# A change to a kernel

A Trainium2 kernel in raw Bass. Each change is traced through the code before it is run; then its result is given, and at the end why.

## The inputs

From the reference program:

~~~python
kernel_name = 'mk_adj_preln_d2_adj_512_1dd73d'
~~~

The reference program's inputs, by name, type and shape:

~~~text
x: float32 [128, 128, 512]
adj: float32 [128, 128, 128]
L0_gnn_W: float32 [8, 512, 64]
L0_gnn_b: float32 [8, 64]
L0_gnn_a_self: float32 [8, 64]
L0_gnn_a_neigh: float32 [8, 64]
L1_gnn_W1: float32 [1024, 512]
L1_gnn_b1: float32 [1024]
L1_gnn_gamma: float32 [1024]
L1_gnn_beta: float32 [1024]
L1_gnn_W2: float32 [512, 1024]
L1_gnn_b2: float32 [512]
~~~

## The kernel

This version passes the check below. Parts that the changes do not touch are left out, as marked.

~~~python
import concourse.bass as bass
from concourse import mybir
from contextlib import ExitStack
F32 = mybir.dt.float32
F32R = mybir.dt.float32r
ALU = mybir.AluOpType
ACT = mybir.ActivationFunctionType
X = mybir.AxisListType.X
P = 128
AHEAD = 5
UNROLL = 4
EPS = 1e-5
SLOPE = 0.2
ABSENT = -float(2 ** 36)
TINY = 1e-30
class Graph:
    def __init__(self, base, loop=None):
        self.base, self.loop = base, loop
    def plus(self, n):
        return Graph(self.base + n, self.loop)
    def within(self, total):
        return self.loop is not None or 0 <= self.base < total
    def slot(self, ring):
        return self.base % ring
    def has(self, back):
        return self.loop is not None or self.base >= back
    def count(self, back=0, per=1):
        n = (self.base + 1 - back) * per
        return n if self.loop is None else self.loop * (UNROLL * per) + n
    def uses(self, ring, per):
        n = (self.base // ring + 1) * per
        return n if self.loop is None else self.loop * (UNROLL // ring * per) + n
def turns(eng, turn, total, before={}):
    loops = (total - AHEAD - 3) // UNROLL
    for t in range(-AHEAD, 2):
        if t in before:
            before[t]()
        turn(Graph(t))
    with eng.Fori(0, loops) as k:
        for u in range(2, UNROLL + 2):
            turn(Graph(u, k))
    for t in range(2 + loops * UNROLL, total + 2):
        turn(Graph(t))
def gnn_two_layers(nc, x, xT, adj2, W0T, b0, a_self, a_neigh, W1T, b1, gammaT, betaT, W2T, b2, out):
    NG, N, D = x.shape
    HEADS = a_self.shape[0]
    UN = D // HEADS
    DH = W1T.shape[1]
    DC, HC = D // P, DH // P
    HALF = 512
    HH = HEADS // 2
    CB = HC // 2
    UE = UN + 1
    D2 = D // 2
    EW = 2 * HEADS
    SELF = HEADS + 2
    ROWS = HEADS + 1
    ctx = ExitStack()
    with ctx:
        def sb(name, shape, dt=F32):
            return ctx.enter_context(nc.sbuf_tensor(name, shape, dt))
        def sem(name):
            return ctx.enter_context(nc.semaphore(name))
        W0_hi, W0_lo = (sb(n, [P, DC, 2, D2 + EW], F32R) for n in ("W0_hi", "W0_lo"))
# ... lines 65 to 86 left out
        G = sb("G", [P, 4, N + 2])
# ... lines 88 to 108 left out
        att = sb("att", [P, HEADS, N])
        att_low = sb("att_low", [P, HEADS, N])
        neg_max = sb("neg_max", [P, HEADS])
        attT = sb("attT", [P, HEADS, N])
        rden = sb("rden", [P, HEADS])
        x1 = sb("x1", [P, 2, D])
# ... lines 115 to 124 left out
        def bank(name, n=1):
            return ctx.enter_context(nc.psum_tensor(name, [P, n * HALF], F32))
        p_w1a = bank("p_w1a")
# ... lines 128 to 136 left out
        s_in = [sem(f"s_in{i}") for i in range(4)]
        s_xT = [sem(f"s_xT{i}") for i in range(2)]
        s_out = [sem(f"s_out{i}") for i in range(2)]
        s_vectors, s_small = sem("s_vectors"), sem("s_small")
        s_raw = [sem(f"s_raw{i}") for i in range(5)]
        k_ones, k_ident = sem("k_ones"), sem("k_ident")
        k_prod_self, k_prod_neigh, k_pulled, k_wa_hi, k_wa_lo, k_e_pad = (sem("k_" + n) for n in ("prod_self", "prod_neigh", "pulled", "wa_hi", "wa_lo", "e_pad"))
        k_hi, k_lo0, k_lo1, k_lo2 = sem("k_hi"), sem("k_lo0"), sem("k_lo1"), sem("k_lo2")
        k_sums, k_sums_sb, k_mean, k_mean_sb, k_cent = sem("k_sums"), sem("k_sums_sb"), sem("k_mean"), sem("k_mean_sb"), sem("k_cent")
        s_stats0, s_mv0, s_ve0, s_rs0, s_xc = (sem("s_" + n) for n in ("stats0", "mv0", "ve0", "rs0", "xc"))
        s_h0_hi, s_h0_lo, s_feats, s_feats_sb = (sem("s_" + n) for n in ("h0_hi", "h0_lo", "feats", "feats_sb"))
        s_e_blk, s_es_low, s_eT, s_en_out, s_en_bc, s_u = (sem("s_" + n) for n in ("e_blk", "es_low", "eT", "en_out", "en_bc", "u"))
        s_mask, s_max, s_neg_s, s_neg_m, s_shifts, s_att = (sem("s_" + n) for n in ("mask", "max", "neg_s", "neg_m", "shifts", "att"))
# ... lines 150 to 156 left out
        en_rows = nc.dram_tensor("en_rows", [ROWS, N], F32, kind="Internal").ap()
        r_blocks = nc.dram_tensor("r_blocks", [P, DH], F32, kind="Internal").ap()
        block = ctx.enter_context(nc.Block())
        W0v, W1v, W2v = (w.rearrange("(c p) n -> p c n", p=P) for w in (W0T, W1T, W2T))
        PIECES = [
# ... lines 162 to 166 left out
        ]
        def piece(n):
            return raw[:, n % 4, :].rearrange("p (c n) -> p c n", c=4)
        def as_laid(n):
            return piece(n) if n else raw[:, 0, :].rearrange("p (c b n) -> p c b n", c=4, b=2)
        SMALL = 5
        a_bc = h
        wa_raw = x1[:, 0, 0:2 * DC * HEADS].rearrange("p (a c n) -> p a c n", a=2, c=DC)
        prod_self = att[:, :, :].rearrange("p h n -> p (h n)")
        prod_neigh = [attT[:, :, :].rearrange("p h n -> p (h n)")[:, 0:D], attT[:, :, :].rearrange("p h n -> p (h n)")[:, D:2 * D],
                      u[:, 1, 0:HH, :].rearrange("p h n -> p (h n)"), u[:, 1, HH:HEADS, :].rearrange("p h n -> p (h n)")]
        sums_sb, mean_sb = z, raw[:, 2, 0:D]
        @block.sync
        def _(sp):
            def nth(g):
                return g.base if g.loop is None else g.loop * UNROLL + g.base
            def load_x(g):
                sp.dma_start(x_in[:, g.slot(4), :], x[bass.ds(nth(g), 1), :, :].rearrange("a p d -> p (a d)")).then_inc(s_in[g.slot(4)], 16)
            def load_adj(g):
                if g.has(4):
                    sp.wait_ge(s_inc, g.count(4))
                    sp.wait_ge(s_mask, g.count(4))
                    sp.wait_ge(s_row, g.count(4))
                sp.dma_start(adj_in[:, g.slot(4), :, :], adj2[bass.ds(nth(g), 1), :, :, :].rearrange("a p t n -> p (a t) n")).then_inc(s_in[g.slot(4)], 16)
            def load(g):
                load_x(g)
                load_adj(g)
            def load_xT(g):
                if g.has(2):
                    sp.wait_ge(s_xc, g.count(2))
                sp.dma_start(xT_in[:, g.slot(2), :, :],
                             xT[bass.ds(nth(g), 1), :, :, :].rearrange("a p c n -> p (a c) n")).then_inc(s_xT[g.slot(2)], 16)
            def load_piece(n):
                if n == 4:
                    sp.wait_ge(k_prod_self, DC)
                    sp.wait_ge(k_prod_neigh, DC)
                    sp.wait_ge(k_lo0, 1)
                sp.dma_start(piece(n), PIECES[n][0]).then_inc(s_raw[n], 16)
            def bc(v, n):
                return v.rearrange("(a n) -> a n", a=1).broadcast_to([P, n])
            load(Graph(0))
            load_xT(Graph(0))
            load_piece(0)
            sp.dma_start(a_bc[:, 0, :], bc(a_self.rearrange("h u -> (h u)"), D)).then_inc(s_vectors, 16)
            sp.dma_start(a_bc[:, 1, :], bc(a_neigh.rearrange("h u -> (h u)"), D)).then_inc(s_vectors, 16)
            load(Graph(1))
            load_xT(Graph(1))
            def turn(t):
                g = t.plus(4)
                if g.within(NG) and (g.loop is not None or g.base >= 2):
                    load_xT(g)
                if t.plus(5).within(NG) and (t.loop is not None or t.base >= -1):
                    load_adj(t.plus(5))
                if g.within(NG + 2):
                    sp.wait_ge(s_eT, g.count())
                    for q in range(4):
                        sp.dma_start(en_rows[:, 32 * q:32 * (q + 1)], eT[32 * q:32 * q + ROWS, :]).then_inc(s_en_out, 16)
                    sp.wait_ge(s_en_out, g.count(per=64))
                    sp.dma_start(u[:, g.slot(2), :, :].rearrange("p h n -> p (h n)"),
                                 en_rows.rearrange("(a h) n -> a (h n)", a=1).broadcast_to([P, ROWS * N])).then_inc(s_en_bc, 16)
                g = t.plus(-2)
                if g.within(NG):
                    sp.wait_ge(s_y_sb, g.count())
                    sp.dma_start(out[bass.ds(nth(g), 1), :, :].rearrange("a p d -> p (a d)"), y[:, g.slot(2), :]).then_inc(s_out[g.slot(2)], 16)
                g = t
                if g.within(NG):
                    sp.wait_ge(s_rB, g.count())
                    sp.dma_start(r_blocks[:, :], rB).then_inc(s_rB_out, 16)
                    sp.wait_ge(s_rB_out, g.count(per=16))
                    for c in range(4):
                        sp.dma_start(rT[32 * c:32 * (c + 1), :].rearrange("a (k q b) -> a k q b", q=4, b=32),
                                     r_blocks.rearrange("(q a) (k c b) -> c a k q b", q=4, c=4, b=32)[c]).then_inc(s_rT, 16)
            def setup_rest():
                sp.dma_start(b0_bc[:, :], bc(b0.rearrange("h u -> (h u)"), D)).then_inc(s_small, 16)
                load(Graph(2))
                sp.dma_start(gamma_beta[:, 0, :], gammaT).then_inc(s_small, 16)
                sp.dma_start(gamma_beta[:, 1, :], betaT).then_inc(s_small, 16)
                load_piece(1)
                load_piece(2)
                load(Graph(3))
                sp.dma_start(b1_bc[:, :], bc(b1, DH)).then_inc(s_small, 16)
                sp.dma_start(b2_bc[:, :], bc(b2, D)).then_inc(s_small, 16)
                load_piece(3)
            def setup_last():
                load_piece(4)
            turns(sp, turn, NG, {-3: setup_rest, -2: setup_last})
            for i in range(2):
                sp.wait_ge(s_out[i], 16 * (NG // 2))
        @block.gpsimd
        def _(pool):
            nc.gpsimd.memset(ident[:, :], 0.0).then_inc(k_ones, 1)
            nc.gpsimd.memset(ones[:, :], 1.0).then_inc(k_ones, 1)
            nc.gpsimd.memset(halfpow[:, :], -0.5).then_inc(k_ones, 1)
            nc.gpsimd.memset(eps[:, :], EPS).then_inc(k_ones, 1)
            nc.gpsimd.memset(neg_one[:, :], -1.0).then_inc(k_ones, 1)
            nc.gpsimd.memset(absent[:, :], ABSENT).then_inc(k_ones, 1)
            nc.gpsimd.memset(G[:, 3, N:N + 2], 1.0).then_inc(k_ones, 1)
            nc.gpsimd.memset(feats[:, :, :, UN:UE], 1.0).then_inc(k_ones, 1)
            pool.wait_ge(k_ones, 8)
            nc.gpsimd.affine_select(out=ident[:, :], in_=ident[:, :], compare_op=ALU.not_equal, fill=1.0,
                                    base=0, pattern=[[-1, P]], channel_multiplier=1).then_inc(k_ident, 1)
            def split_rest(n, his, lo):
                pool.wait_ge(k_hi, his)
                nc.gpsimd.tensor_tensor(PIECES[n][2], as_laid(n), PIECES[n][1], ALU.subtract).then_inc(lo, 1)
            def setup_w0():
                pool.wait_ge(s_raw[0], 16)
                pool.wait_ge(s_vectors, 32)
                for c in range(DC):
                    nc.gpsimd.tensor_tensor(prod_neigh[c], piece(0)[:, c, :], a_bc[:, 1, :], ALU.mult).then_inc(k_prod_neigh, 1)
                split_rest(0, 1, k_lo0)
            def setup_w2():
                for n in (3, 4):
                    split_rest(n, n + 1, k_lo2)
            def rstd(g, mv, ve, rs, s_mv, s_ve, s_rs):
                pool.wait_ge(s_mv, g.count())
                nc.gpsimd.tensor_tensor(ve[:, :], mv[:, 1:2], eps[:, :], ALU.add).then_inc(s_ve, 1)
                pool.wait_ge(s_ve, g.count())
                nc.gpsimd.tensor_tensor(rs, ve[:, :], halfpow[:, :], ALU.pow).then_inc(s_rs, 1)
            def turn(t):
                g = t.plus(2)
                if g.within(NG):
                    pool.wait_ge(s_mask, g.count())
                    pool.wait_ge(s_en_bc, g.plus(2).count(per=16))
                    nc.gpsimd.tensor_tensor(u[:, g.slot(2), 0:HEADS, :], u[:, g.slot(2), 0:HEADS, :],
                                            mask[:, :].unsqueeze(1).broadcast_to([P, HEADS, N]), ALU.add).then_inc(s_u, 1)
                g = t.plus(4)
                if g.within(NG):
# ... lines 294 to 297 left out
                    nc.gpsimd.tensor_tensor(xc[:, :, :], xT_in[:, g.slot(2), :, :],
                                            u[:, g.slot(2), HEADS, :].unsqueeze(1).broadcast_to([P, DC, N]),
                                            ALU.subtract).then_inc(s_xc, 1)
                g = t
                if g.within(NG):
                    if g.has(2):
                        pool.wait_ge(s_z, g.count(2))
                    pool.wait_ge(s_ve2, g.count())
                    nc.gpsimd.tensor_tensor(rs2[:, g.slot(2):g.slot(2) + 1], ve2[:, :], halfpow[:, :], ALU.pow).then_inc(s_rs2, 1)
                    s, s4 = g.slot(2), g.slot(4)
                    if g.plus(2).within(NG):
                        pool.wait_ge(s_shifts, g.plus(2).count())
                    pool.wait_ge(s_hs, g.count())
                    pool.wait_ge(s_x1, g.count())
                    nc.gpsimd.tensor_tensor(rest[s4], x1[:, s, :], rest[s4], ALU.add).then_inc(s_xh, 1)
                    if g.base == 0:
                        pool.wait_ge(s_small, SMALL * 16)
                    pool.wait_ge(s_xh, g.count())
                    nc.gpsimd.tensor_tensor(rest[s4], rest[s4], b2_bc[:, :], ALU.add).then_inc(s_rest, 1)
                g = t.plus(1)
                if g.within(NG):
# ... lines 319 to 321 left out
                    pool.wait_ge(s_ve1, g.count())
                    nc.gpsimd.tensor_tensor(rs1[:, :], ve1[:, :], halfpow[:, :], ALU.pow).then_inc(s_rs1, 1)
                g = t.plus(2)
                if g.within(NG):
# ... lines 326 to 328 left out
                    nc.gpsimd.tensor_tensor(beT[:, 0:N], inc[:, g.slot(2), 1, :],
                                            inv[:, g.plus(-1).slot(4), 1:2].broadcast_to([P, N]), ALU.mult).then_inc(s_beT, 1)
                    nc.gpsimd.tensor_copy(beT[:, N:N + 1], adj_in[:, g.slot(4), 1, 0:1]).then_inc(s_row, 1)
                g = t.plus(-1)
                if g.within(NG):
# ... lines 334 to 336 left out
                    nc.gpsimd.tensor_tensor(G_lo[:, :], G[:, g.slot(4), 0:N], G_hi[:, :],
                                            ALU.subtract).then_inc(s_G_lo, 1)
                    pool.wait_ge(s_z_hi, g.count())
                    nc.gpsimd.tensor_tensor(z_lo[:, :], z[:, :], z_hi[:, :], ALU.subtract).then_inc(s_z_lo, 1)
                g = t.plus(5)
                if g.within(NG):
                    if g.has(1):
                        pool.wait_ge(s_rs0, g.count(1))
                    if g.has(4):
                        pool.wait_ge(s_feats_sb, g.count(4, per=2))
                        pool.wait_ge(s_es_low, g.count(4))
                    rstd(g, mv0, ve0, rs0[:, g.slot(4):g.slot(4) + 1], s_mv0, s_ve0, s_rs0)
            turns(pool, turn, NG, {-3: setup_w0, 0: setup_w2})
        @block.scalar
        def _(act):
            def rounded(n):
                act.wait_ge(s_raw[n], 16)
                if n >= 3:
                    act.wait_ge(k_cent, n - 2)
                nc.scalar.activation(PIECES[n][1], as_laid(n), ACT.Copy).then_inc(k_hi, 1)
            def copy_sums():
                act.wait_ge(k_sums, 1)
                nc.scalar.activation(sums_sb[0:2, :], p_w1a[0:2, :], ACT.Copy).then_inc(k_sums_sb, 1)
            def copy_means():
                act.wait_ge(k_mean, 2)
                act.wait_ge(k_lo1, 2)
                nc.scalar.activation(mean_sb, p_w1a[:, :], ACT.Copy, scale=1.0 / DH).then_inc(k_mean_sb, 1)
                nc.scalar.activation(t_bc[:, :], p_tb[:, :], ACT.Copy).then_inc(k_mean_sb, 1)
            rounded(0)
            def exps(g, half):
                act.wait_ge(s_shifts, g.count())
                if g.has(1):
                    act.wait_ge(s_attT, g.count(1))
                    act.wait_ge(s_att, g.count(1, per=2))
                for i in range(half * HH, (half + 1) * HH):
                    nc.scalar.activation(att[:, i, :], u[:, g.slot(2), i, :], ACT.Exp, bias=shifts[:, 0, i:i + 1])
                    last = nc.scalar.activation(att_low[:, i, :], u[:, g.slot(2), i, :], ACT.Exp, bias=shifts[:, 1, i:i + 1],
                                                scale=SLOPE)
                last.then_inc(s_exp, 1)
            def turn(t):
                if t.plus(1).within(NG):
                    exps(t.plus(1), 1)
# ... lines 379 to 453 left out
                if g.within(NG):
                    act.wait_ge(s_nm1, g.count())
                    if g.has(2):
                        act.wait_ge(s_hg, g.count(2))
                        act.wait_ge(s_xh, g.count(2))
                    nc.scalar.activation(h[:, g.slot(2), :], x1[:, g.slot(2), :], ACT.Relu, bias=nm1[:, :]).then_inc(s_h, 1)
                    if g.base == 0:
                        rounded(3)
# ... lines 462 to 485 left out
            def setup_w1a():
                rounded(1)
            def setup_w1b():
                rounded(2)
            def setup_w2b():
                rounded(4)
            turns(act, turn, NG, {-2: setup_w1a, -1: setup_w1b, 0: setup_w2b})
        @block.vector
        def _(dve):
            nc.vector.memset(e_blk[:, :], 0.0).then_inc(k_e_pad, 1)
            dve.wait_ge(k_e_pad, 1)
            def setup_wa():
                dve.wait_ge(s_raw[0], 16)
                dve.wait_ge(s_vectors, 32)
                for c in range(DC):
                    if c >= 2:
                        dve.wait_ge(k_pulled, c - 1)
                    nc.vector.tensor_tensor(prod_self[:, c % 2 * D:(c % 2 + 1) * D], piece(0)[:, c, :], a_bc[:, 0, :],
                                            ALU.mult).then_inc(k_prod_self, 1)
                    dve.wait_ge(k_prod_self, c + 1)
                    nc.vector.reduce_sum(wa_raw[:, 0, c, :], prod_self[:, c % 2 * D:(c % 2 + 1) * D].rearrange("p (h u) -> p h u", u=UN),
                                         X).then_inc(k_pulled, 1)
                for c in range(DC):
                    dve.wait_ge(k_prod_neigh, c + 1)
                    nc.vector.reduce_sum(wa_raw[:, 1, c, :], prod_neigh[c].rearrange("p (h u) -> p h u", u=UN),
                                         X).then_inc(k_pulled, 1)
                dve.wait_ge(k_pulled, 2 * DC)
                for a in range(2):
                    cols = slice(D2 + a * HEADS, D2 + (a + 1) * HEADS)
                    nc.vector.tensor_copy(W0_hi[:, :, 0, cols], wa_raw[:, 1 - a, :, :]).then_inc(k_wa_hi, 1)
                for a in range(2):
                    cols = slice(D2 + a * HEADS, D2 + (a + 1) * HEADS)
                    dve.wait_ge(k_wa_hi, a + 1)
                    nc.vector.tensor_tensor(W0_lo[:, :, 0, cols], wa_raw[:, 1 - a, :, :], W0_hi[:, :, 0, cols],
                                            ALU.subtract).then_inc(k_wa_lo, 1)
            def rest_of(n):
                dve.wait_ge(k_hi, n + 1)
                nc.vector.tensor_tensor(PIECES[n][2], piece(n), PIECES[n][1], ALU.subtract).then_inc(k_lo1, 1)
            def centre(m):
                for c in range(CB):
                    last = nc.vector.scalar_tensor_tensor(
                        piece(3 + m)[:, c, :], piece(3 + m)[:, c, :], gamma_beta[:, 0, m * CB + c:m * CB + c + 1],
                        mean_sb, ALU.mult, ALU.subtract)
                last.then_inc(k_cent, 1)
            def larger(g, half):
                dve.wait_ge(s_exp, g.count(per=2) - 1 + half)
                heads = slice(half * HH, (half + 1) * HH)
                nc.vector.tensor_tensor(att[:, heads, :], att[:, heads, :], att_low[:, heads, :], ALU.max).then_inc(s_att, 1)
            def feats_of(g, b, scale):
                nc.vector.scalar_tensor_tensor(feats[:, g.slot(2), b * HH:(b + 1) * HH, 0:UN],
                                               (p_fa, p_fb)[b][:, 0:D2].rearrange("p (h u) -> p h u", u=UN), scale,
                                               b0_bc[:, b * D2:(b + 1) * D2].rearrange("p (h u) -> p h u", u=UN),
                                               ALU.mult, ALU.add).then_inc(s_feats_sb, 1)
            def turn(t):
                g = t.plus(2)
                if g.within(NG):
# ... lines 542 to 549 left out
                    nc.vector.tensor_scalar(e_blk[:, 0:2 * SELF].rearrange("p (a n) -> p a n", a=2)[:, :, 0:HEADS],
                                            p_fa[:, D2:D2 + EW].rearrange("p (a h) -> p a h", a=2), scale, None,
                                            ALU.mult).then_inc(s_e_blk, 1)
                    nc.vector.tensor_scalar(e_blk[:, SELF + HEADS:SELF + EW], p_fa[:, D2 + HEADS:D2 + EW], scale, SLOPE,
                                            ALU.mult, ALU.mult).then_inc(s_es_low, 1)
                    if g.has(2):
                        dve.wait_ge(s_o, g.count(2))
# ... lines 557 to 601 left out
                if g.within(NG):
                    dve.wait_ge(s_inc, g.count())
                    nc.vector.reduce_sum(G[:, g.plus(-1).slot(4), N + 1:N + 2], inc[:, g.slot(2), 1, :], X).then_inc(s_sizes, 1)
                if g.within(NG + 1):
                    if g.within(NG):
# ... lines 607 to 613 left out
                if g.within(NG):
                    dve.wait_ge(s_w1, g.count(per=2))
                    nc.vector.scalar_tensor_tensor(r[:, HALF:DH], p_w1b[:, :], inv[:, g.slot(4), 0:1],
                                                   b1_bc[:, HALF:DH], ALU.mult, ALU.add).then_inc(s_pre, 1)
                g = t.plus(-2)
                if g.within(NG):
# ... lines 620 to 623 left out
                    nc.vector.scalar_tensor_tensor(y[:, g.slot(2), :], p_tb[:, :], inv[:, g.slot(4), 0:1],
                                                   rest[g.slot(4)], ALU.mult, ALU.add).then_inc(s_y_sb, 1)
                g = t
                if g.within(NG):
                    dve.wait_ge(s_r, g.count(per=2))
                    if g.has(1):
                        dve.wait_ge(s_rB_out, g.count(1, per=16))
                    if g.base == 0:
                        dve.wait_ge(k_lo2, 2)
                    nc.vector.transpose(rB, r[:, :]).then_inc(s_rB, 1)
                if t.base == -1:
                    rest_of(2)
                if t.base == -2:
                    rest_of(1)
                g = t.plus(2)
                if g.within(NG):
                    dve.wait_ge(s_u, g.count())
                    nc.vector.reduce_max(neg_max[:, :], u[:, g.slot(2), 0:HEADS, :], X, negate=True).then_inc(s_max, 1)
                    dve.wait_ge(s_max, g.count())
                    nc.vector.tensor_tensor(neg_s[:, :], neg_max[:, :], e_blk[:, SELF:SELF + HEADS], ALU.subtract).then_inc(s_neg_s, 1)
                    dve.wait_ge(s_neg_s, g.count())
                    nc.vector.scalar_tensor_tensor(neg_m[:, :], neg_s[:, :], SLOPE, neg_s[:, :], ALU.mult, ALU.min).then_inc(s_neg_m, 1)
                    dve.wait_ge(s_neg_m, g.count())
                    dve.wait_ge(s_es_low, g.count())
                    if g.has(1):
                        dve.wait_ge(s_exp, g.count(1, per=2))
                    nc.vector.tensor_tensor(shifts[:, :, :], e_blk[:, SELF:SELF + EW].rearrange("p (a h) -> p a h", a=2),
                                            neg_m[:, :].unsqueeze(1).broadcast_to([P, 2, HEADS]), ALU.add).then_inc(s_shifts, 1)
                g = t.plus(1)
                if g.within(NG):
                    s = g.slot(2)
                    dve.wait_ge(s_o, g.count())
                    nc.vector.reciprocal(rden[:, :].rearrange("p (b h) -> p b h", b=2), p_o[:, :, :, UN]).then_inc(s_rden, 1)
                    dve.wait_ge(s_rden, g.count())
                    nc.vector.tensor_tensor(o_sc.rearrange("p (b h u) -> p b h u", b=2, u=UN),
                                            p_o[:, :, :, 0:UN],
                                            rden[:, :].rearrange("p (b h) -> p b h", b=2).unsqueeze(3).broadcast_to([P, 2, HH, UN]),
                                            ALU.mult).then_inc(s_osc, 1)
                if g.within(NG):
                    dve.wait_ge(s_osc, g.count())
# ... lines 664 to 667 left out
                    dve.wait_ge(s_x1, g.count())
                    nc.vector.bn_stats(st1[:, :], x1[:, s, :]).then_inc(s_stats1, 1)
                g = t.plus(2)
                if g.within(NG + 1):
# ... lines 672 to 676 left out
                    nc.vector.scalar_tensor_tensor(inv[:, g.plus(-1).slot(4), :], G[:, g.plus(-1).slot(4), N:N + 2], 0.0, inv0[:, :],
                                                   ALU.is_gt, ALU.mult).then_inc(s_inv, 1)
                if t.plus(1).within(NG):
                    g = t.plus(1)
# ... lines 681 to 685 left out
                    nc.vector.tensor_scalar(ve1[:, :], mv1[:, 1:2], EPS, None, ALU.add).then_inc(s_ve1, 1)
                    nc.vector.tensor_scalar(nm1[:, :], mv1[:, 0:1], -1.0, None, ALU.mult).then_inc(s_nm1, 1)
                    dve.wait_ge(s_G_sb, g.count())
                    if g.has(1):
                        dve.wait_ge(s_hg, g.count(1))
                    dve.wait_ge(s_rs1, g.count())
                    nc.vector.tensor_scalar(G_rs[:, :], G[:, g.slot(4), 0:N], rs1[:, :], None, ALU.mult).then_inc(s_G_rs, 1)
                if t.base == -1:
                    dve.wait_ge(k_mean_sb, 2)
                    centre(0)
                    centre(1)
                if t.plus(2).within(NG):
                    larger(t.plus(2), 0)
                g = t.plus(-1)
                if g.within(NG):
                    dve.wait_ge(s_w2, g.count())
                    dve.wait_ge(s_rs2, g.count())
                    if g.has(1):
                        dve.wait_ge(s_z_lo, g.count(1))
                    nc.vector.scalar_tensor_tensor(z[:, :], p_w1a[:, :], rs2[:, g.slot(2):g.slot(2) + 1], t_bc[:, :],
                                                   ALU.mult, ALU.add).then_inc(s_z, 1)
                g = t.plus(5)
                if g.within(NG):
# ... lines 709 to 713 left out
                        dve.wait_ge(s_eT, g.count(1))
                if t.plus(1).within(NG):
                    dve.wait_ge(s_hg_hi, t.plus(1).count())
                    nc.vector.tensor_tensor(hg_lo[:, :], p_w1b[:, :], hg_hi[:, :], ALU.subtract).then_inc(s_hg_lo, 1)
                if g.within(NG):
                    nc.vector.bn_aggr(mv0, st0[:, :]).then_inc(s_mv0, 1)
            turns(dve, turn, NG, {-3: setup_wa})
        @block.tensor
        def _(pe):
            mm = nc.tensor.matmul
            pe.wait_ge(k_ident, 1)
            def sums():
                pe.wait_ge(s_raw[3], 16)
                pe.wait_ge(s_raw[4], 16)
                pe.wait_ge(s_small, SMALL * 16)
                for c in range(HC):
                    last = mm(p_w1a[0:2, :], gamma_beta[:, :, c],
                              piece(3 + c // CB)[:, c % CB, :], start=c == 0, stop=c == HC - 1)
                last.then_inc(k_sums, 1)
            def spread():
                pe.wait_ge(k_sums_sb, 1)
                for row, dst in ((0, p_w1a), (1, p_tb)):
                    mm(dst[:, :], ident[0:2, row:row + 1].broadcast_to([2, P]), sums_sb[0:2, :],
                       start=True, stop=True).then_inc(k_mean, 1)
            def three(dst, hi, lo, w_hi, w_lo, first, final):
                mm(dst, hi, w_hi, start=first, stop=False)
                mm(dst, hi, w_lo, start=False, stop=False)
                return mm(dst, lo, w_hi, start=False, stop=final)
            def high(dst, hi, w_hi, w_lo, first):
                mm(dst, hi, w_hi, start=first, stop=False)
                mm(dst, hi, w_lo, start=False, stop=False)
            def low(dst, lo, w_hi, final):
                return mm(dst, lo, w_hi, start=False, stop=final)
            def part(c):
                return slice(c * P, (c + 1) * P)
            def hidden(g, half, dst):
                n = slice(half * HALF, (half + 1) * HALF)
                for c in range(DC):
                    high(dst[:, :], hg_hi[:, part(c)], W1_hi[:, c, n], W1_lo[:, c, n], c == 0)
                pe.wait_ge(s_hg_lo, g.count())
                for c in range(DC):
                    last = low(dst[:, :], hg_lo[:, part(c)], W1_hi[:, c, n], c == DC - 1)
                last.then_inc(s_w1, 1)
            def features(c, b):
                dst, n = ((p_fa, D2 + EW), (p_fb, D2))[b]
                return three(dst[:, 0:n], h0[:, c, 0, :], h0[:, c, 1, :], W0_hi[:, c, b, 0:n], W0_lo[:, c, b, 0:n], c == 0, c == DC - 1)
            def transposes(dst, src, s):
                for c in range(HALF // P):
                    last = nc.tensor.transpose(dst[:, c * P:(c + 1) * P], src[:, c * P:(c + 1) * P], ident[:, :])
                last.then_inc(s, 1)
            def turn(t):
                g = t
# ... lines 766 to 772 left out
                if g.within(NG):
# ... lines 774 to 777 left out
                    three(p_tb[:, :], G_hi[:, :], G_lo[:, :], z_hi[:, :], z_lo[:, :],
                          True, True).then_inc(s_y, 1)
                g = t.plus(1)
                if g.within(NG):
# ... lines 782 to 784 left out
                    for i in range(HEADS):
                        last = nc.tensor.transpose(p_att[:, i * N:(i + 1) * N], att[:, i, :], ident[:, :])
                    last.then_inc(s_attT, 1)
                g = t.plus(3)
                if g.within(NG):
                    pe.wait_ge(s_h0_lo, g.count())
                    if g.base == 0:
                        pe.wait_ge(k_lo0, 1)
                        pe.wait_ge(k_wa_lo, 2)
                    if g.has(1):
                        pe.wait_ge(s_feats_sb, g.count(1, per=2))
                    for c in range(2):
                        features(c, 0)
                        features(c, 1)
                g = t.plus(1)
                if g.within(NG):
                    pe.wait_ge(s_attT_sb, g.count())
                    pe.wait_ge(s_feats_sb, g.count(per=2))
                    for i in range(HEADS):
                        last = mm(p_o[:, i // HH, i % HH, :], attT[:, i, :], feats[:, g.slot(2), i, :], start=True, stop=True)
                    last.then_inc(s_o, 1)
                if t.base == -1:
                    pe.wait_ge(s_G_sb, 1)
                    spread()
                g = t.plus(-1)
                if g.within(NG):
# ... lines 811 to 813 left out
                    for c in range(HC):
                        if g.base == 0 and c % CB == 0:
                            pe.wait_ge(k_lo2, 1 + c // CB)
                        high(p_w1a[:, :], rT_hi[:, part(c)], W2_hi[:, c, :], W2_lo[:, c, :], c == 0)
                    pe.wait_ge(s_rT_lo, g.count())
                    for c in range(HC):
                        last = low(p_w1a[:, :], rT_lo[:, part(c)], W2_hi[:, c, :], c == HC - 1)
                    last.then_inc(s_w2, 1)
                g = t.plus(3)
                if g.within(NG):
                    features(2, 0)
                g = t.plus(1)
                if g.within(NG):
# ... lines 827 to 830 left out
                    for c in range(DC):
                        last = mm(p_w1b[:, c * P:(c + 1) * P], h[:, g.slot(2), c * P:(c + 1) * P], G_rs[:, :],
                                  start=True, stop=True)
                    last.then_inc(s_hg, 1)
                g = t.plus(3)
                if g.within(NG):
# ... lines 837 to 840 left out
                if g.within(NG):
# ... lines 842 to 847 left out
                    if g.has(4):
                        pe.wait_ge(s_y_sb, g.count(4))
                    mm(p_G, inc[:, g.slot(2), 1, :], beT[:, :], start=True, stop=True).then_inc(s_G, 1)
            def setup_w1():
                pe.wait_ge(k_lo1, 2)
                pe.wait_ge(k_mean_sb, 2)
            turns(pe, turn, NG, {-1: sums, 0: setup_w1})
_INS = ["x", "xT", "adj2", "W0T", "b0", "a_self", "a_neigh", "W1T", "b1", "gammaT", "betaT", "W2T", "b2"]
def kernel(x, adj, L0_gnn_W, L0_gnn_b, L0_gnn_a_self, L0_gnn_a_neigh, L1_gnn_W1, L1_gnn_b1, L1_gnn_gamma,
           L1_gnn_beta, L1_gnn_W2, L1_gnn_b2):
    import numpy as np
    import concourse.bacc as bacc
    from concourse.bass_utils import run_bass_kernel_spmd
    adj = np.asarray(adj)
    f = np.asarray(L0_gnn_W).shape[1]
    laid = {
        "x": x,
        "xT": np.asarray(x).transpose(0, 2, 1).reshape(len(x), -1, P, np.asarray(x).shape[1]).transpose(0, 2, 1, 3),
        "adj2": np.stack([adj, adj.transpose(0, 2, 1)], axis=2),
        "W0T": np.asarray(L0_gnn_W).transpose(1, 0, 2).reshape(f, -1),
        "b0": L0_gnn_b, "a_self": L0_gnn_a_self, "a_neigh": L0_gnn_a_neigh,
        "W1T": np.asarray(L1_gnn_W1).T, "b1": L1_gnn_b1,
        "gammaT": np.asarray(L1_gnn_gamma).reshape(-1, P).T, "betaT": np.asarray(L1_gnn_beta).reshape(-1, P).T,
        "W2T": np.asarray(L1_gnn_W2).T, "b2": L1_gnn_b2,
    }
    nc = bacc.Bacc("TRN2", target_bir_lowering=False, num_devices=1)
    arrays, args = {}, []
    for name in _INS:
        a = np.ascontiguousarray(laid[name])
        arrays[f"in_{name}"] = a
        args.append(nc.dram_tensor(f"in_{name}", a.shape, mybir.dt.from_np(a.dtype), kind="ExternalInput").ap())
    out = nc.dram_tensor("out", arrays["in_x"].shape, F32, kind="ExternalOutput").ap()
    gnn_two_layers(nc, *args, out)
    got = run_bass_kernel_spmd(nc, [arrays], core_ids=[0])
    return got.results[0]["out"]
~~~

## The check

Each version is built for the chip and then run in the instruction-level simulator with its race detector on. The run must end, and the outputs must be finite and agree with the reference within bounds. A version can fail by a data race, a semaphore race, a deadlock, NaN or inf, wrong values, a read of memory that it has not written, or a refusal by the build. The simulator fills memory that was never written with NaN and refuses most reads of bytes that still belong to an earlier tile. The race detector takes semaphore waits and drains, with what follows from them, as order. Queue order serves between TensorE's matmuls and transposes, except in the row-tile case below; on another engine it does not order a compute instruction's write after an earlier compute instruction's read, whatever the distance. It also counts as data races, when nothing orders them, two engines on one PSUM bank and 32-partition quadrant, reads included; two matmuls from different row tiles of one tiling mode into one bank and quadrant; and two Pool instructions in which different Q7 cores both read or both write the same 16 partitions, the cores being counted from each operand's start partition. A wait on an engine's compute instruction covers its earlier compute instructions. Most reads of SBUF or PSUM bytes last written under another tensor's name are refused, padding included.

## Change 1, to the kernel above

~~~diff
--- before.py
+++ after.py
@@ -41,9 +41,9 @@
             turn(Graph(u, k))
     for t in range(2 + loops * UNROLL, total + 2):
         turn(Graph(t))
-def gnn_two_layers(nc, x, xT, adj2, W0T, b0, a_self, a_neigh, W1T, b1, gammaT, betaT, W2T, b2, out):
+def gnn_two_layers(nc, x, xT, adj2, W0T, W0U, b0, a_diag, W1T, b1, gammaT, betaT, W2T, b2, out):
     NG, N, D = x.shape
-    HEADS = a_self.shape[0]
+    HEADS = b0.shape[0]
     UN = D // HEADS
     DH = W1T.shape[1]
     DC, HC = D // P, DH // P
@@ -140,7 +140,8 @@
         s_vectors, s_small = sem("s_vectors"), sem("s_small")
         s_raw = [sem(f"s_raw{i}") for i in range(5)]
         k_ones, k_ident = sem("k_ones"), sem("k_ident")
-        k_prod_self, k_prod_neigh, k_pulled, k_wa_hi, k_wa_lo, k_e_pad = (sem("k_" + n) for n in ("prod_self", "prod_neigh", "pulled", "wa_hi", "wa_lo", "e_pad"))
+        s_w0u = sem("s_w0u")
+        k_wa, k_wa_hi, k_wa_lo, k_e_pad = (sem("k_" + n) for n in ("wa", "wa_hi", "wa_lo", "e_pad"))
         k_hi, k_lo0, k_lo1, k_lo2 = sem("k_hi"), sem("k_lo0"), sem("k_lo1"), sem("k_lo2")
         k_sums, k_sums_sb, k_mean, k_mean_sb, k_cent = sem("k_sums"), sem("k_sums_sb"), sem("k_mean"), sem("k_mean_sb"), sem("k_cent")
         s_stats0, s_mv0, s_ve0, s_rs0, s_xc = (sem("s_" + n) for n in ("stats0", "mv0", "ve0", "rs0", "xc"))
@@ -170,11 +171,9 @@
         def as_laid(n):
             return piece(n) if n else raw[:, 0, :].rearrange("p (c b n) -> p c b n", c=4, b=2)
         SMALL = 5
-        a_bc = h
-        wa_raw = x1[:, 0, 0:2 * DC * HEADS].rearrange("p (a c n) -> p a c n", a=2, c=DC)
-        prod_self = att[:, :, :].rearrange("p h n -> p (h n)")
-        prod_neigh = [attT[:, :, :].rearrange("p h n -> p (h n)")[:, 0:D], attT[:, :, :].rearrange("p h n -> p (h n)")[:, D:2 * D],
-                      u[:, 1, 0:HH, :].rearrange("p h n -> p (h n)"), u[:, 1, HH:HEADS, :].rearrange("p h n -> p (h n)")]
+        w0u = [att[:, :, :].rearrange("p (c k) n -> p c (k n)", c=2), att_low[:, :, :].rearrange("p (c k) n -> p c (k n)", c=2)]
+        a_sb = sb("a_sb", [P, DC, 2, 2])
+        wa_ps = p_w1a[:, 0:DC * EW].rearrange("p (c n) -> p c n", c=DC)
         sums_sb, mean_sb = z, raw[:, 2, 0:D]
         @block.sync
         def _(sp):
@@ -196,21 +195,16 @@
                     sp.wait_ge(s_xc, g.count(2))
                 sp.dma_start(xT_in[:, g.slot(2), :, :],
                              xT[bass.ds(nth(g), 1), :, :, :].rearrange("a p c n -> p (a c) n")).then_inc(s_xT[g.slot(2)], 16)
-            def load_piece(n):
-                if n == 4:
-                    sp.wait_ge(k_prod_self, DC)
-                    sp.wait_ge(k_prod_neigh, DC)
-                    sp.wait_ge(k_lo0, 1)
-                sp.dma_start(piece(n), PIECES[n][0]).then_inc(s_raw[n], 16)
+            def load_last_piece():
+                sp.wait_ge(k_hi, 1)
+                sp.wait_ge(k_lo0, 1)
+                sp.dma_start(piece(4), PIECES[4][0]).then_inc(s_raw[4], 16)
             def bc(v, n):
                 return v.rearrange("(a n) -> a n", a=1).broadcast_to([P, n])
             load(Graph(0))
             load_xT(Graph(0))
-            load_piece(0)
-            sp.dma_start(a_bc[:, 0, :], bc(a_self.rearrange("h u -> (h u)"), D)).then_inc(s_vectors, 16)
-            sp.dma_start(a_bc[:, 1, :], bc(a_neigh.rearrange("h u -> (h u)"), D)).then_inc(s_vectors, 16)
+            sp.dma_start(a_sb[:, :, :, :], a_diag).then_inc(s_vectors, 16)
             load(Graph(1))
-            load_xT(Graph(1))
             def turn(t):
                 g = t.plus(4)
                 if g.within(NG) and (g.loop is not None or g.base >= 2):
@@ -237,19 +231,16 @@
                         sp.dma_start(rT[32 * c:32 * (c + 1), :].rearrange("a (k q b) -> a k q b", q=4, b=32),
                                      r_blocks.rearrange("(q a) (k c b) -> c a k q b", q=4, c=4, b=32)[c]).then_inc(s_rT, 16)
             def setup_rest():
+                load_xT(Graph(1))
                 sp.dma_start(b0_bc[:, :], bc(b0.rearrange("h u -> (h u)"), D)).then_inc(s_small, 16)
-                load(Graph(2))
                 sp.dma_start(gamma_beta[:, 0, :], gammaT).then_inc(s_small, 16)
                 sp.dma_start(gamma_beta[:, 1, :], betaT).then_inc(s_small, 16)
-                load_piece(1)
-                load_piece(2)
+                load(Graph(2))
                 load(Graph(3))
                 sp.dma_start(b1_bc[:, :], bc(b1, DH)).then_inc(s_small, 16)
                 sp.dma_start(b2_bc[:, :], bc(b2, D)).then_inc(s_small, 16)
-                load_piece(3)
-            def setup_last():
-                load_piece(4)
-            turns(sp, turn, NG, {-3: setup_rest, -2: setup_last})
+                load_last_piece()
+            turns(sp, turn, NG, {-3: setup_rest})
             for i in range(2):
                 sp.wait_ge(s_out[i], 16 * (NG // 2))
         @block.gpsimd
@@ -265,18 +256,6 @@
             pool.wait_ge(k_ones, 8)
             nc.gpsimd.affine_select(out=ident[:, :], in_=ident[:, :], compare_op=ALU.not_equal, fill=1.0,
                                     base=0, pattern=[[-1, P]], channel_multiplier=1).then_inc(k_ident, 1)
-            def split_rest(n, his, lo):
-                pool.wait_ge(k_hi, his)
-                nc.gpsimd.tensor_tensor(PIECES[n][2], as_laid(n), PIECES[n][1], ALU.subtract).then_inc(lo, 1)
-            def setup_w0():
-                pool.wait_ge(s_raw[0], 16)
-                pool.wait_ge(s_vectors, 32)
-                for c in range(DC):
-                    nc.gpsimd.tensor_tensor(prod_neigh[c], piece(0)[:, c, :], a_bc[:, 1, :], ALU.mult).then_inc(k_prod_neigh, 1)
-                split_rest(0, 1, k_lo0)
-            def setup_w2():
-                for n in (3, 4):
-                    split_rest(n, n + 1, k_lo2)
             def rstd(g, mv, ve, rs, s_mv, s_ve, s_rs):
                 pool.wait_ge(s_mv, g.count())
                 nc.gpsimd.tensor_tensor(ve[:, :], mv[:, 1:2], eps[:, :], ALU.add).then_inc(s_ve, 1)
@@ -346,7 +325,7 @@
                         pool.wait_ge(s_feats_sb, g.count(4, per=2))
                         pool.wait_ge(s_es_low, g.count(4))
                     rstd(g, mv0, ve0, rs0[:, g.slot(4):g.slot(4) + 1], s_mv0, s_ve0, s_rs0)
-            turns(pool, turn, NG, {-3: setup_w0, 0: setup_w2})
+            turns(pool, turn, NG)
         @block.scalar
         def _(act):
             def rounded(n):
@@ -362,6 +341,12 @@
                 act.wait_ge(k_lo1, 2)
                 nc.scalar.activation(mean_sb, p_w1a[:, :], ACT.Copy, scale=1.0 / DH).then_inc(k_mean_sb, 1)
                 nc.scalar.activation(t_bc[:, :], p_tb[:, :], ACT.Copy).then_inc(k_mean_sb, 1)
+            act.dma_start(piece(0), PIECES[0][0]).then_inc(s_raw[0], 16)
+            W0Uv = W0U.rearrange("(b c p) n -> b p c n", b=2, p=P)
+            for b in range(2):
+                act.dma_start(w0u[b], W0Uv[b]).then_inc(s_w0u, 16)
+            for n in range(1, 4):
+                act.dma_start(piece(n), PIECES[n][0]).then_inc(s_raw[n], 16)
             rounded(0)
             def exps(g, half):
                 act.wait_ge(s_shifts, g.count())
@@ -494,33 +479,15 @@
         def _(dve):
             nc.vector.memset(e_blk[:, :], 0.0).then_inc(k_e_pad, 1)
             dve.wait_ge(k_e_pad, 1)
-            def setup_wa():
-                dve.wait_ge(s_raw[0], 16)
-                dve.wait_ge(s_vectors, 32)
-                for c in range(DC):
-                    if c >= 2:
-                        dve.wait_ge(k_pulled, c - 1)
-                    nc.vector.tensor_tensor(prod_self[:, c % 2 * D:(c % 2 + 1) * D], piece(0)[:, c, :], a_bc[:, 0, :],
-                                            ALU.mult).then_inc(k_prod_self, 1)
-                    dve.wait_ge(k_prod_self, c + 1)
-                    nc.vector.reduce_sum(wa_raw[:, 0, c, :], prod_self[:, c % 2 * D:(c % 2 + 1) * D].rearrange("p (h u) -> p h u", u=UN),
-                                         X).then_inc(k_pulled, 1)
-                for c in range(DC):
-                    dve.wait_ge(k_prod_neigh, c + 1)
-                    nc.vector.reduce_sum(wa_raw[:, 1, c, :], prod_neigh[c].rearrange("p (h u) -> p h u", u=UN),
-                                         X).then_inc(k_pulled, 1)
-                dve.wait_ge(k_pulled, 2 * DC)
-                for a in range(2):
-                    cols = slice(D2 + a * HEADS, D2 + (a + 1) * HEADS)
-                    nc.vector.tensor_copy(W0_hi[:, :, 0, cols], wa_raw[:, 1 - a, :, :]).then_inc(k_wa_hi, 1)
-                for a in range(2):
-                    cols = slice(D2 + a * HEADS, D2 + (a + 1) * HEADS)
-                    dve.wait_ge(k_wa_hi, a + 1)
-                    nc.vector.tensor_tensor(W0_lo[:, :, 0, cols], wa_raw[:, 1 - a, :, :], W0_hi[:, :, 0, cols],
-                                            ALU.subtract).then_inc(k_wa_lo, 1)
-            def rest_of(n):
+            def rest_of(n, lo):
                 dve.wait_ge(k_hi, n + 1)
-                nc.vector.tensor_tensor(PIECES[n][2], piece(n), PIECES[n][1], ALU.subtract).then_inc(k_lo1, 1)
+                nc.vector.tensor_tensor(PIECES[n][2], as_laid(n), PIECES[n][1], ALU.subtract).then_inc(lo, 1)
+            def setup_w0():
+                rest_of(0, k_lo0)
+                dve.wait_ge(k_wa, 1)
+                nc.vector.tensor_copy(W0_hi[:, :, 0, D2:D2 + EW], wa_ps).then_inc(k_wa_hi, 1)
+                dve.wait_ge(k_wa_hi, 1)
+                nc.vector.tensor_tensor(W0_lo[:, :, 0, D2:D2 + EW], wa_ps, W0_hi[:, :, 0, D2:D2 + EW], ALU.subtract).then_inc(k_wa_lo, 1)
             def centre(m):
                 for c in range(CB):
                     last = nc.vector.scalar_tensor_tensor(
@@ -629,12 +596,14 @@
                     if g.has(1):
                         dve.wait_ge(s_rB_out, g.count(1, per=16))
                     if g.base == 0:
+                        rest_of(3, k_lo2)
+                        rest_of(4, k_lo2)
                         dve.wait_ge(k_lo2, 2)
                     nc.vector.transpose(rB, r[:, :]).then_inc(s_rB, 1)
                 if t.base == -1:
-                    rest_of(2)
+                    rest_of(2, k_lo1)
                 if t.base == -2:
-                    rest_of(1)
+                    rest_of(1, k_lo1)
                 g = t.plus(2)
                 if g.within(NG):
                     dve.wait_ge(s_u, g.count())
@@ -717,10 +686,17 @@
                     nc.vector.tensor_tensor(hg_lo[:, :], p_w1b[:, :], hg_hi[:, :], ALU.subtract).then_inc(s_hg_lo, 1)
                 if g.within(NG):
                     nc.vector.bn_aggr(mv0, st0[:, :]).then_inc(s_mv0, 1)
-            turns(dve, turn, NG, {-3: setup_wa})
+            turns(dve, turn, NG, {-3: setup_w0})
         @block.tensor
         def _(pe):
             mm = nc.tensor.matmul
+            pe.wait_ge(s_vectors, 16)
+            pe.wait_ge(s_w0u, 32)
+            for f in range(DC):
+                for c in range(DC):
+                    last = mm(wa_ps[:, f, :].rearrange("p (a h) -> p a h", a=2)[:, :, 2 * c:2 * c + 2],
+                              w0u[c // 2][:, c % 2, f * P:(f + 1) * P], a_sb[:, c, :, :], start=True, stop=True)
+            last.then_inc(k_wa, 1)
             pe.wait_ge(k_ident, 1)
             def sums():
                 pe.wait_ge(s_raw[3], 16)
@@ -790,7 +766,7 @@
                     pe.wait_ge(s_h0_lo, g.count())
                     if g.base == 0:
                         pe.wait_ge(k_lo0, 1)
-                        pe.wait_ge(k_wa_lo, 2)
+                        pe.wait_ge(k_wa_lo, 1)
                     if g.has(1):
                         pe.wait_ge(s_feats_sb, g.count(1, per=2))
                     for c in range(2):
@@ -852,20 +828,25 @@
                 pe.wait_ge(k_lo1, 2)
                 pe.wait_ge(k_mean_sb, 2)
             turns(pe, turn, NG, {-1: sums, 0: setup_w1})
-_INS = ["x", "xT", "adj2", "W0T", "b0", "a_self", "a_neigh", "W1T", "b1", "gammaT", "betaT", "W2T", "b2"]
+_INS = ["x", "xT", "adj2", "W0T", "W0U", "b0", "a_diag", "W1T", "b1", "gammaT", "betaT", "W2T", "b2"]
 def kernel(x, adj, L0_gnn_W, L0_gnn_b, L0_gnn_a_self, L0_gnn_a_neigh, L1_gnn_W1, L1_gnn_b1, L1_gnn_gamma,
            L1_gnn_beta, L1_gnn_W2, L1_gnn_b2):
     import numpy as np
     import concourse.bacc as bacc
     from concourse.bass_utils import run_bass_kernel_spmd
     adj = np.asarray(adj)
-    f = np.asarray(L0_gnn_W).shape[1]
+    heads, f, units = np.asarray(L0_gnn_W).shape
+    a_diag = np.zeros((2, units, heads // 2, 2, 2), np.float32)
+    for k, a in enumerate((L0_gnn_a_neigh, L0_gnn_a_self)):
+        for p in range(2):
+            a_diag[p, :, :, k, p] = np.asarray(a)[p::2, :].T
     laid = {
         "x": x,
         "xT": np.asarray(x).transpose(0, 2, 1).reshape(len(x), -1, P, np.asarray(x).shape[1]).transpose(0, 2, 1, 3),
         "adj2": np.stack([adj, adj.transpose(0, 2, 1)], axis=2),
         "W0T": np.asarray(L0_gnn_W).transpose(1, 0, 2).reshape(f, -1),
-        "b0": L0_gnn_b, "a_self": L0_gnn_a_self, "a_neigh": L0_gnn_a_neigh,
+        "W0U": np.asarray(L0_gnn_W).transpose(0, 2, 1).reshape(-1, f),
+        "b0": L0_gnn_b, "a_diag": a_diag.reshape(2 * units, heads // 2, 2, 2),
         "W1T": np.asarray(L1_gnn_W1).T, "b1": L1_gnn_b1,
         "gammaT": np.asarray(L1_gnn_gamma).reshape(-1, P).T, "betaT": np.asarray(L1_gnn_beta).reshape(-1, P).T,
         "W2T": np.asarray(L1_gnn_W2).T, "b2": L1_gnn_b2,
~~~

### Trace

1. The hunks, in order.
   - Signature: W0U and a_diag come in, a_self and a_neigh go; HEADS comes from b0.
   - Semaphores: s_w0u and k_wa are new; the prod and pulled ones go.
   - Buffers: w0u views att and att_low, a_sb is new, wa_ps views p_w1a. a_bc, wa_raw and prod_* go.
   - sync: pieces 0-3 leave this queue, load_last_piece is new, load_xT(Graph(1)) moves into setup_rest, s_vectors gets one DMA, and the -2 hook goes.
   - gpsimd: the split_rest work goes.
   - scalar: six DMAs are issued up front.
   - vector: rest_of takes its semaphore, setup_w0 replaces setup_wa, and pieces 3 and 4 are split at graph 0.
   - tensor: 16 matmuls come first; the k_wa_lo wait becomes 1.
   - Host: W0U and a_diag are built.

2. Shapes. The passing views need HEADS*N = 2D (prod_neigh) and four chunks per piece, which fits N=128, D=512, HEADS=8, UN=64, DC=4, EW=16. att is [128, 8, 128]; `"p (c k) n -> p c (k n)", c=2` gives [128, 2, 512]. W0U is [512, 512]; `(b c p)` with b=2 gives c=2, p=128, so each W0Uv[b] is [128, 2, 512] and matches. a_diag reshapes to (128, 4, 2, 2), as a_sb. wa_ps is 64 of the bank's 512 columns.

3. Values. Row chunk c of W0U holds heads 2c and 2c+1, with partition = parity*64 + unit. a_diag[parity, unit, c, k, parity] holds a[2c+parity, unit] and is zero for the other parity. So the matmul with w0u[c//2][:, c%2, f*128:(f+1)*128] yields feature m of block f against columns (a, 2c:2c+2). For c=0, heads 0,1; for c=3, w0u[1] chunk 1, heads 6,7. k=0 is neigh and k=1 self. The old code put wa_raw[1-a], so neigh first: same column order. The values agree.

4. Do 16 start=True matmuls into one bank harm each other? The Trainium skill (PSUM page) says first_mm clears bits and not data, and each matmul overwrites its own columns. None accumulates, and the 16 sets of four columns are disjoint and cover all 64. Closed.

5. Who writes w0u and a_sb before PE reads? Two DMAs add 32 to s_w0u and PE waits 32; a_sb adds 16 to s_vectors and PE waits 16. Both are full counts, as the DMA page requires. The bytes are under att, att_low and a_sb, the names read.

6. Can att be overwritten too early? exps writes att for graph 0 after `act.wait_ge(s_shifts, 1)`. That increment is DVE's, far after `dve.wait_ge(k_wa, 1)` in setup_w0 at -3, and k_wa sits on the last matmul, which covers the earlier ones. att_low is covered by the same wait.

7. Bank p_w1a. DVE reads wa_ps twice; the second read increments k_wa_lo. The next printed PE write to the bank is sums at -1. PE's turn(-3) has g=0 for t.plus(3) and waits k_wa_lo 1 before that. ACT first reads p_w1a after k_sums. Between k_wa and k_wa_lo, printed PE work uses other banks. No collision. The subtraction takes one PSUM and one SBUF input, legal for VectorE; its W0_hi read follows `dve.wait_ge(k_wa_hi, 1)`.

8. W0_hi and W0_lo: columns 256:272 come from DVE, the rest from ACT and DVE. PE waits k_lo0 1, which follows DVE's k_hi 1 wait, and k_wa_lo 1. With the single wide copy the count 1 is the total, so the changed 2 to 1 fits.

9. Raw slots. Pieces 0-3 go to slots 0-3 with one semaphore each. Piece 4 reuses slot 0: its DMA waits k_hi 1 (ACT has read) and k_lo0 1 (DVE has read). Those are the only readers left. mean_sb overwrites slot 2 after `act.wait_ge(k_lo1, 2)`, which means pieces 1 and 2 are both split. Moving pieces 1-3 before SP's s_eT wait would matter only if raw held something earlier; the printed lines show none.

10. Does load_last_piece deadlock? SP is in setup_rest, before turn(-3). It needs ACT's rounded(0), from the prologue, and DVE's rest_of(0), at -3 before DVE's own turn(-3). DVE must finish turn(-4), whose printed tail waits s_eT 1; SP's turn(-4) needs the same value. That path uses graphs 0 and 1 of x and xT(0), all loaded in SP's prologue. No arc leads back to SP's -3.

11. xT(1) is now issued after SP's turn(-4). Pool uses xc for t.plus(4): graph 0 at -4, graph 1 at -3. SP issues it first in setup_rest, ahead of its turn(-3) wait for s_eT 2. Graph 2 of x, read by t.plus(5) at -3, also lies in setup_rest, but is it behind a wait? load(Graph(2)) and load(Graph(3)) precede load_last_piece. No cycle. The semaphore s_xT[1] still has one user at a time.

12. Split of pieces 3 and 4 at turn 0: rest_of(3) waits k_hi 4 and rest_of(4) waits k_hi 5. rounded(3) follows the graph-0 Relu and rounded(4) is the ACT hook at 0; both need k_cent 1 and 2, incremented at DVE's -1. The Relu's turn is partly left out, but x1 and nm1 for graph 0 come at -1, so k_hi reaches 4, then 5. rounded(4) also waits s_raw[4], issued in setup_rest. DVE then waits k_lo2 2 before writing rB. PE at turn 1 waits k_lo2 1, then 2; DVE increments in order. k_hi's five increments all come from ACT's queue.

13. Lost Pool waits: the removed block guarded prod_neigh in attT and u[:, 1], and a_bc in h; no setup use of these remains, nor of x1. SP's former waits on k_prod_* guarded readers of piece 0 that are gone. s_small still receives b0, gamma, beta, b1, b2 = 5*16 = 80, matching SMALL.

14. Could a_sb, allocated after nc.Block() is entered, be a problem? It comes before every engine function, has its own name and adds 64 bytes per partition. The full SBUF sum cannot be formed. ACT and SP may both issue HWDGE copies; the six ACT DMAs are plain, same dtype, with whole 128-partition outer dims.

15. Weighing. No step leads to a failure. The riskiest new access is DVE's PSUM read of wa_ps against PE's later sums in that bank; `pe.wait_ge(k_wa_lo, 1)` at turn(-3) closes it. The next is piece 4 over slot 0, closed by k_hi and k_lo0. Remaining doubt lies in omitted aliases of raw and in the late allocation. The forecast is a pass.

Verdict before the run: it passes the check (chance of passing: 85 in 100).

### Result

The version passed the check. It also gave the right result on a Trainium2 chip.

## Why change 1 passed

A near version deadlocked:

~~~text
DeadlockException: Deadlock detected!
simulate(): machine quiescent with 10 timeline(s) still parked — deadlock:
  Core 0: DVE waits for an instruction of its own.
  The program has branches, so an instruction said to be still to come may never run.
  Core 0: DVE is stuck at I-2032 (StreamTranspose, kernel.py:600): k_lo2 (Sem125) is 0 and must be >= 2. DVE I-2067 (TensorTensor, kernel.py:484) would add 1, but comes 19 instructions after this wait, on the same engine; 1 more instruction would add to it.
[cut]
~~~

From that version to this one:

~~~diff
--- before.py
+++ after.py
@@ -597,4 +597,6 @@
                         dve.wait_ge(s_rB_out, g.count(1, per=16))
                     if g.base == 0:
+                        rest_of(3, k_lo2)
+                        rest_of(4, k_lo2)
                         dve.wait_ge(k_lo2, 2)
                     nc.vector.transpose(rB, r[:, :]).then_inc(s_rB, 1)
@@ -664,7 +666,4 @@
                 if t.plus(2).within(NG):
                     larger(t.plus(2), 0)
-                if t.base == 0:
-                    rest_of(3, k_lo2)
-                    rest_of(4, k_lo2)
                 g = t.plus(-1)
                 if g.within(NG):
~~~

The easiest place to break is `dve.wait_ge(k_lo2, 2)` in graph 0's block before `nc.vector.transpose(rB, r[:, :])`. Earlier, Pool incremented `k_lo2` in `setup_w2`, so another engine could meet the wait. The change moves both splits to the Vector engine, the same queue that waits. In this version `rest_of(3, k_lo2)` and `rest_of(4, k_lo2)` stand directly before the wait, so its two increments are issued ahead of it.

Their own waits are met from outside. `k_hi` 4 comes from `rounded(3)` after graph 0's Relu. `k_hi` 5 comes from `rounded(4)`, the Scalar hook before turn 0. The `k_cent` counts those need come from `centre(0)` and `centre(1)` at turn -1, on the Vector queue itself but ahead of turn 0.

The near version placed the two calls after `larger(t.plus(2), 0)`, later in the same turn. Its message names exactly this: the StreamTranspose I-2032 has `k_lo2` 0 and needs 2, while I-2067, which would add 1, comes 19 instructions later on the same engine, and one more would add to it.

The rule comes from the code and the message: a wait on an in-order queue cannot be met by increments issued behind it. The Trainium skill's PSUM page states that VectorE queues are strict FIFO.

The trace in hindsight. Step 12 decided it: it took the splits of pieces 3 and 4, followed `k_hi` to 4 and 5, and noted that "DVE then waits k_lo2 2 before writing rB", after both calls. It named DVE as both waiter and incrementer but did not say that on one queue their order decides between a pass and a deadlock, and step 15 ranked the read of `wa_ps` and the reuse of slot 0 higher. Steps 7, 9, 10 and 12 rest partly on left-out lines, in the PE and ACT turns and in `PIECES`. The pass settles step 14's doubt about allocating `a_sb` after `nc.Block()` and step 15's doubt about aliases of `raw`, as far as the check goes; the chip result was right as well.

To carry over. When work that increments a semaphore moves to the engine that already waits on it, check that every increment the wait counts is issued before the wait on that queue, and that the moved work's own waits can be met without anything that stands behind them on that queue.
